# A change to a kernel

A Trainium2 kernel in raw Bass. Each change is traced through the code before it is run; then its result is given, and at the end why.

## The inputs

The reference program's inputs, by name, type and shape:

~~~text
L0_attn_x: float32 [4, 1024, 256]
L0_attn_Wq: float32 [256, 256]
L0_attn_bq: float32 [256]
L0_attn_Wk: float32 [256, 256]
L0_attn_bk: float32 [256]
L0_attn_Wv: float32 [256, 256]
L0_attn_bv: float32 [256]
L0_attn_W1: float32 [256, 256]
L0_attn_b1: float32 [256]
L0_attn_W2: float32 [1024, 256]
L0_attn_b2: float32 [1024]
L0_attn_W3: float32 [256, 1024]
L0_attn_b3: float32 [256]
L0_ffn_Wq: float32 [256, 256]
L0_ffn_Wk: float32 [256, 256]
L0_ffn_Wv: float32 [256, 256]
L0_ffn_Wo: float32 [256, 256]
L0_ffn_g1: float32 [256]
L0_ffn_b1: float32 [256]
L0_ffn_g2: float32 [256]
L0_ffn_b2: float32 [256]
L0_ffn_Wg: float32 [256, 8]
L0_ffn_W1: float32 [8, 256, 128]
L0_ffn_W2: float32 [8, 128, 256]
~~~

## The kernel

This version passes the check below. Parts that the changes do not touch are left out, as marked.

~~~python
from contextlib import ExitStack
import concourse.bass as bass
from concourse import mybir
ACT = mybir.ActivationFunctionType
ALU = mybir.AluOpType
AX = mybir.AxisListType
F32 = mybir.dt.float32
F32R = mybir.dt.float32r
BF16 = mybir.dt.bfloat16
U32 = mybir.dt.uint32
P = 128
B, S, D = 4, 1024, 256
HID = 1024
NH, DK = 16, 16
NE, EH = 8, 128
T = S // P
K = D // P
HALF = 512
C = S // HALF
TH = T // C
M2 = HID // P
# ... lines 22 to 29 stand in the diff
class Signal:
    def __init__(self, ctx, nc, name, per, credit=0):
        self.sem, self.per, self.credit = nc.alloc_semaphore(name), per, credit
    def at(self, b, n, more=0):
        n += self.credit
        assert n > 0
        return b * self.per + more + n
# ... lines 37 to 78 left out
    def tile_stats(self, dve, b, t, src):
        dve.bn_stats(self.stats[:, t, :], src).then_inc(self.stats_done.sem, 1)
    def half_moments(self, dve, b, c):
        dve.wait_ge(self.stats_done.sem, self.stats_done.at(b, TH * c + TH))
        dve.sem_inc(self.stats_seen, 1)
        for t in range(TH * c, TH * c + TH):
            dve.bn_aggr(self.mean_var[:, t, :], self.stats[:, t, :]).then_inc(self.moments_done.sem, 1)
        dve.wait_ge(self.moments_done.sem, self.moments_done.at(b, TH * c + TH))
        dve.tensor_scalar(self.var_eps[:, TH * c:TH * c + TH], self.mean_var[:, TH * c:TH * c + TH, 1],
                          LN_EPS, None, ALU.add).then_inc(self.eps_added.sem, 1)
    def half_rstd(self, pool, b, c):
        pool.wait_ge(self.eps_added.sem, self.eps_added.at(b, c + 1))
        half = slice(TH * c, TH * c + TH)
        pool.tensor_tensor(self.rstd[:, half], self.var_eps[:, half], self.mhalf[:, 0:TH],
                           ALU.pow).then_inc(self.rstd_ready.sem, 1)
    def wait_rstd(self, eng, b, c):
        eng.wait_ge(self.rstd_ready.sem, self.rstd_ready.at(b, c + 1))
    def normalise(self, dve, t, dst, src):
        return dve.tensor_scalar(dst, src, self.mean_var[:, t, 0:1], self.rstd[:, t:t + 1],
                                 ALU.subtract, ALU.mult)
def three_products(pe, out, w, m, first, last):
    pe.matmul(out, w[0], m[0], start=first, stop=False)
    pe.matmul(out, w[0], m[1], start=False, stop=False)
    return pe.matmul(out, w[1], m[0], start=False, stop=last)
def cosine_block(nc, outer, ident, mhalf, x, x1, weights, b_qk, b_v, b_1, b_2, b_3):
    wqk, wv, w1, w2, w3 = weights
    with ExitStack() as ctx:
        def sb(name, shape, dt=F32):
            return ctx.enter_context(nc.sbuf_tensor(name, shape, dt))
        def signal(name, per, credit=0):
            return Signal(ctx, nc, name, per, credit)
# ... lines 110 to 114 left out
        x_res = qk[:, 0:T // 2, :].rearrange("p t (u d) -> p (t u) d", u=2)
        xn = qk[:, T // 2:T, :].rearrange("p t (u d) -> p (t u) d", u=2)
        xT = pair("xT", [P, K, S])
# ... lines 118 to 121 left out
        oT = pair("oT", [P, K, HALF])
# ... lines 123 to 135 left out
        banks = ctx.enter_context(nc.psum_tensor("banks", [P, 8, HALF], F32))
        X, Y = 0, 4
# ... lines 138 to 154 left out
        v_ready = signal("v_ready", T // 2)
# ... lines 156 to 167 left out
        den_inverted = signal("den_inverted", T)
        o_done = signal("o_done", T)
        oT_ready = signal("oT_ready", 2 * K)
        oT_hi = signal("oT_hi", 2 * K)
        oT_lo = signal("oT_lo", 2 * K)
# ... lines 173 to 187 left out
        x1b = x1.rearrange("b (t p) d -> b p t d", p=P)
# ... lines 189 to 200 left out
            def batch(b, last):
                if not last:
                    sp.wait_ge(x_normed.sem, x_normed.at(b, T))
                    load_x(b + 1)
                sp.wait_ge(qkT_ready.sem, qkT_ready.at(b, 4 * K))
                sp.dma_start(x_res, xb[b]).then_inc(xres_loaded.sem, 16)
                for c in range(C):
                    sp.wait_ge(x1_done.sem, x1_done.at(b, TH * c + TH))
                    sp.dma_start(x1b[b, :, TH * c:TH * c + TH, :], tok[:, TH * c:TH * c + TH, :])\
                        .then_inc(x1_stored[c].sem, 16)
# ... lines 211 to 220 left out
            def batch(b, last):
                for c in range(C):
                    pool.wait_ge(floored.sem, floored.at(b, c + 1))
                    half = slice(TH * c, TH * c + TH)
                    pool.tensor_tensor(rnorm[:, half, :], ssq_floor[:, half, :],
                                       mhalf[:, 0:2 * TH].rearrange("p (t u) -> p t u", u=2),
                                       ALU.pow).then_inc(rnorm_ready.sem, 1)
                if not last:
                    for c in range(C):
                        ln_in.half_rstd(pool, b + 1, c)
                for c in range(C):
                    ln_out.half_rstd(pool, b, c)
# ... lines 233 to 345 left out
            def input_rows(b):
                for c in range(C):
                    dve.wait_ge(x_loaded[c].sem, x_loaded[c].at(b, 16))
                    for t in range(TH * c, TH * c + TH):
                        ln_in.tile_stats(dve, b, t, x_in[:, t, :])
                    ln_in.half_moments(dve, b, c)
                for c in range(C):
                    ln_in.wait_rstd(dve, b, c)
                    for t in range(TH * c, TH * c + TH):
                        ln_in.normalise(dve, t, xn[:, t, :], x_in[:, t, :]).then_inc(x_normed.sem, 1)
# ... lines 356 to 415 left out
        def _(pe):
# ... lines 417 to 492 left out
            with pe.Fori(0, B) as b:
# ... lines 494 to 521 left out
                for n in range(4 * K):
                    c, which, k = n // (2 * K), n // K % 2, n % K
# ... lines 524 to 544 left out
def expert_block(nc, ident, mhalf, x1, out, weights, wg_in, cols):
    wqk, wv, wo, w1, w2 = weights
    with ExitStack() as ctx:
        def sb(name, shape, dt=F32):
            return ctx.enter_context(nc.sbuf_tensor(name, shape, dt))
        def signal(name, per, credit=0):
            return Signal(ctx, nc, name, per, credit)
# ... lines 552 to 576 stand in the diff
        neg_lo = sb("neg_lo", [T, 2, P], BF16)
# ... lines 578 to 591 left out
        cwT = sb("cwT", [TH * NE, C, P])
# ... lines 593 to 601 stand in the diff
        ln_o = LayerNorm(ctx, nc, "ln_o", mhalf)
        STEPS, STEP_GAP = 19, 6
        NST, NM, NMT = 2 * T, T + 1, NH * (T + 1)
        consts = nc.alloc_semaphore("b_consts_loaded")
        prepared = nc.alloc_semaphore("b_buffers_prepared")
        taken = {eng: nc.alloc_semaphore(f"wait_taken_{eng}") for eng in ("sp", "pool", "dve", "pe")}
        x1_loaded = [signal(f"b_x1_loaded{c}", 16) for c in range(C)]
        z_done = signal("z_done", T)
        a_normed = signal("a_normed", T)
# ... lines 611 to 613 left out
        f_lo = signal("f_lo", 2 * K, 2)
        NQ = 2 * K * C
        qk_ready = signal("b_qk_ready", NQ)
        part1_done = signal("part1_done", NQ)
# ... lines 618 to 628 stand in the diff
        neg_hi_done = signal("neg_hi_done", NH, 2)
        neg_lo_done = signal("neg_lo_done", NH, 2)
        st_ready = signal("st_ready", NH * NST)
# ... lines 632 to 645 stand in the diff
        xfT_ready = signal("xfT_ready", 2 * K)
# ... lines 647 to 659 left out
        up_done = signal("up_done", C * NE, C * NE)
        up_hi = signal("up_hi", C * NE)
        up_lo = signal("up_lo", C * NE)
        down_ready = signal("down_ready", T)
# ... lines 664 to 670 stand in the diff
        def m_index(q):
# ... lines 672 to 675 left out
        def _(sp):
# ... lines 677 to 692 stand in the diff
                        sp.wait_ge(st_ready.sem, st_ready.at(b, NST * (j + 1), i * HPI * NST))
                        sp.sem_inc(taken["sp"], 1)
# ... lines 695 to 736 stand in the diff
                        sp.wait_ge(cw_spread.sem, cw_spread.at(b, c))
# ... lines 738 to 750 stand in the diff
        def _(pool):
            for sig in (neg_hi_done, neg_lo_done):
                pool.sem_inc(sig.sem, sig.credit)
# ... lines 754 to 766 stand in the diff
                                   neg_hi[:, slot % 2, :]).then_inc(shift_loaded[slot].sem, 16)
            def negate_max(b, i, j, ring):
                slot = j % HPI
                pool.wait_ge(max_read.sem, max_read.at(b, ring, i * HPI * NM))
# ... lines 771 to 782 left out
            def head_values(b, i, j):
                pool.wait_ge(pv_done.sem, pv_done.at(b, 4 * (j - 1), i * HPI * 4))
                pool.sem_inc(taken["pool"], 1)
                first = i * HPI * DK + j * DK
                pool.tensor_copy(vh[:, j % 2, :, 0:DK], v[:, :, bass.ds(first, DK)]).then_inc(vh_ready.sem, 1)
            def heads(b, i, last):
                for j in range(HPI):
                    if not (last and j == HPI - 1):
# ... lines 791 to 807 stand in the diff
                    pool.wait_ge(cw_row_loaded.sem, cw_row_loaded.at(b, 16 * (c + 1)))
                    if c > 0:
                        pool.wait_ge(up_done.sem, up_done.at(b, NE * c))
                    pool.sem_inc(taken["pool"], 1)
# ... lines 812 to 820 stand in the diff
                act.wait_ge(st_ready.sem, st_ready.at(b, NST * j + n + 1, i * HPI * NST))
                if n % 4 == 0:
                    act.wait_ge(pv_done.sem, pv_done.at(b, 4 * j + n // 4 - 3, i * HPI * 4))
# ... lines 824 to 837 stand in the diff
                    c, k = divmod(n, K)
                    act.wait_ge(xT_ready.sem, xT_ready.at(b, n + 1))
                    act.wait_ge(f_lo.sem, f_lo.at(b, n - 1))
                    act.activation(f32[:, n % 2, :], banks[:, X + n, :], ACT.Identity, bias=col["b1"][:, k:k + 1],
                                   scale=col["g1"][:, k:k + 1]).then_inc(f_done.sem, 1)
                    act.wait_ge(f_done.sem, f_done.at(b, n + 1))
                    act.activation(xT[0][:, k, HALF * c:HALF * c + HALF], f32[:, n % 2, :], ACT.Copy)\
                        .then_inc(f_hi.sem, 1)
# ... lines 846 to 866 stand in the diff
                        act.wait_ge(xfT_ready.sem, xfT_ready.at(b, n + 1))
                        act.activation(xf32[:, k, :], banks[:, (X, Y)[c] + k, :], ACT.Identity,
                                       bias=col["b2"][:, k:k + 1], scale=col["g2"][:, k:k + 1]).then_inc(xf_done.sem, 1)
# ... lines 870 to 878 left out
                    for n in range(NE * c, NE * c + NE):
                        act.wait_ge(up_done.sem, up_done.at(b, n + 1))
                        act.activation(hidden[0][:, n % NE, :], f32[:, n % 2, :], ACT.Copy).then_inc(up_hi.sem, 1)
        @block.vector
        def _(dve):
# ... lines 884 to 890 stand in the diff
                dve.wait_ge(neg_lo_done.sem, neg_lo_done.at(b, head - 1, i * HPI))
                dve.tensor_scalar(neg[:, head % 2, :], banks[0:T, 2 * (step % 2), 0:P], -1.0, None, ALU.mult)\
                    .then_inc(max_read.sem, 1)
            def tile_maximum(b, i, head, q, done):
                step = done - 1
# ... lines 896 to 924 stand in the diff
                    dve.tensor_tensor(z[:, t, :], banks[:, (X, Y)[c] + t % 4, 0:D], z[:, t, :], ALU.add)\
                        .then_inc(x2_done.sem, 1)
                    dve.wait_ge(x2_done.sem, x2_done.at(b, t + 1))
                    ln_m.tile_stats(dve, b, t, z[:, t, :])
# ... lines 929 to 938 left out
            def choose_experts(b, c):
                half, done = slice(TH * c, TH * c + TH), STEPS * c
# ... lines 941 to 995 left out
            def block_rows(b, tiles):
                for t in tiles:
                    dve.wait_ge(down_ready.sem, down_ready.at(b, t + 1))
                    dve.tensor_tensor(xn[:, t, :], banks[:, Y + t % 4, 0:D], z[:, t, :], ALU.add)\
                        .then_inc(y_done.sem, 1)
                    dve.wait_ge(y_done.sem, y_done.at(b, t + 1))
                    ln_o.tile_stats(dve, b, t, xn[:, t, :])
            def block_output(b, c):
# ... lines 1004 to 1035 stand in the diff
                    dve.wait_ge(f_hi.sem, f_hi.at(b, n + 1))
                    dve.tensor_tensor(xT[1][:, k, half], f32[:, n % 2, :], xT[0][:, k, half].bitcast(F32),
                                      ALU.subtract).then_inc(f_lo.sem, 1)
                for n in range(NQ + 1):
                    if n < NQ:
# ... lines 1041 to 1054 stand in the diff
                for q in range(T):
                    tile_maximum(b, 0, 1, q, T + 1 + q + 1)
# ... lines 1057 to 1064 stand in the diff
                expert_input_lo(b, 0)
# ... lines 1066 to 1074 left out
                ln_o.half_moments(dve, b, 0)
                expert_hidden(b, 1)
                block_output(b, 0)
# ... lines 1078 to 1092 stand in the diff
                    mm = pe.matmul(banks[:, 2 * pair_of + c, :], q_stack[0:STACK, slot, P * q:P * q + P],
                                   k_stack[0:STACK, slot, HALF * c:HALF * c + HALF], start=True, stop=True)
                mm.then_inc(max_ready.sem, 1)
            def transpose_maxima(b, i, head, done, need):
# ... lines 1097 to 1099 left out
            def transposed_scores(b, i, j, n):
                kt, c, slot = n // C, n % C, j
# ... lines 1102 to 1105 left out
                rows = STACK + SHIFT_ROWS
                pe.matmul(banks[:, ST + n % 2, :], k_stack[0:rows, slot, P * kt:P * kt + P],
                          q_stack[0:rows, slot, HALF * c:HALF * c + HALF], start=True, stop=True)\
                    .then_inc(st_ready.sem, 1)
            def weigh_values(b, i, j, g):
                pe.wait_ge(exp_done.sem, exp_done.at(b, NST * j + 4 * g + 4, i * HPI * NST))
# ... lines 1112 to 1122 stand in the diff
                    base, more = RING_0 + NM * j, not (last and j >= HPI - 2)
# ... lines 1124 to 1143 left out
            def project_attention(b, c):
# ... lines 1145 to 1154 stand in the diff
                pe.wait_ge(x2_done.sem, x2_done.at(b, TH * (c + 1)))
# ... lines 1156 to 1208 left out
            with pe.Fori(0, B) as b:
                for n in range(2 * K):
                    c, k = divmod(n, K)
                    if n == 0:
                        pe.wait_ge(up_done.sem, up_done.at(b, 0))
# ... lines 1214 to 1220 stand in the diff
                    if n == 0:
                        pe.wait_ge(y_done.sem, y_done.at(b, 0))
                    if n < C:
                        pe.wait_ge(f_lo.sem, f_lo.at(b, K * (n + 1)))
                    if n >= 4:
                        pe.wait_ge(rest_done.sem, rest_done.at(b, n - 3))
                    for k in range(K):
                        first = D * which + P * m
# ... lines 1229 to 1249 stand in the diff
                pe.wait_ge(max_read.sem, max_read.at(b, NMT))
                pe.wait_ge(exp_done.sem, exp_done.at(b, NH * NST))
                pe.wait_ge(o_copied.sem, o_copied.at(b, NH))
                project_attention(b, 0)
                project_attention(b, 1)
                expert_input(b, 0)
                gate_rows(b, 0)
# ... lines 1257 to 1265 left out
def build(nc, a, out):
    x = a["x"]
    x1 = nc.dram_tensor("x1_rows", [B, S, D], F32).ap()
    with ExitStack() as ctx:
        ident = ctx.enter_context(nc.sbuf_tensor("ident", [P, P], F32))
        mhalf = ctx.enter_context(nc.sbuf_tensor("minus_half", [P, 2 * T], F32))
        def rows(w):
# ... lines 1273 to 1275 left out
        with nc.cleanup_on_exit(), ExitStack() as inner:
            wqk, wv, w1 = (pair(inner, n, [P, K, w]) for n, w in (("wqk", 2 * D), ("wv", D), ("w1", D)))
# ... lines 1278 to 1282 left out
        with ExitStack() as inner:
            wqk, wv, wo = (pair(inner, n, [P, K, w]) for n, w in (("uqk", 2 * D), ("uv", D), ("uo", D)))
# ... lines 1285 to 1311 left out
~~~

## The check

Each version is built for the chip and then run in the instruction-level simulator with its race detector on. The run must end, and the outputs must be finite and agree with the reference within bounds. A version can fail by a data race, a semaphore race, a deadlock, NaN or inf, wrong values, a read of memory that it has not written, or a refusal by the build. The simulator fills memory that was never written with NaN and refuses most reads of bytes that still belong to an earlier tile.

## Change 1, to the kernel above

~~~diff
--- before.py
+++ after.py
@@ -22,8 +22,10 @@
 LN_EPS = 1e-5
 NORM_FLOOR = 1e-24
 PARTS = 3
-STACK = 6 * DK
+NPOS = 6
+STACK = NPOS * DK
 SHIFT_ROWS = 2
+QUARTER = S // 4
 HPI = 4
 VW = 32
 LAST_M = 9
@@ -552,25 +554,28 @@
         def pair(name, shape):
             return sb(f"{name}_hi", shape, F32R), sb(f"{name}_lo", shape, F32R)
         z = sb("z", [P, T, D])
+        z_next = sb("z_next", [P, T, D])
         xn = sb("xn", [P, T, D])
         cut = pair("cut", [P, NE * HALF])
         xT = [m[:, 0:K * S].rearrange("p (k s) -> p k s", k=K) for m in cut]
-        oT = [m[:, K * S:2 * K * S].rearrange("p (c k s) -> p c k s", c=C, k=K) for m in cut]
+        oT = [m[:, K * S:2 * K * S].rearrange("p (k s) -> p k s", k=K) for m in cut]
         hidden = [m[:, :].rearrange("p (e s) -> p e s", e=NE) for m in cut]
         v = sb("v_rows", [P, T, D])
         vh = sb("v_head", [P, 2, T, VW])
         f32 = sb("f32_b", [P, 2, HALF])
-        parts = sb("parts", [P, 2, PARTS, HALF], BF16)
         q_stack = sb("q_stack", [P, HPI, S], BF16)
         k_stack = sb("k_stack", [P, HPI, S], BF16)
-        probs = sb("probs", [P, 4 * 4, HALF])
+        probs = sb("probs", [P, 2 * T, HALF])
+        parts = probs[:, 0:2 * K * PARTS, :].bitcast(BF16).rearrange("p (n a) s -> p n a s", a=PARTS)
         cw_all = probs[:, 0:8, :].rearrange("p n s -> p (n s)")
         cw_row = probs[:, 8:16, :].rearrange("p n s -> p (n s)")
-        o_out = sb("o_out", [P, 2, HALF])
-        o_in = sb("o_in", [P, 4, K, HALF])
-        xf32 = sb("xf32", [P, K, HALF])
+        o_out = sb("o_out", [P, 2, QUARTER])
+        inv_out = sb("inv_out", [P, 2, QUARTER])
+        o_num = sb("o_num", [P, K, S])
+        o_inv = sb("o_inv", [P, K, S])
+        xf32 = o_num[:, 0, :].rearrange("p (k s) -> p k s", k=K)
+        x_res = o_inv[:, :, :].rearrange("p k (t d) -> p (k t) d", d=D)
         xfT = pair("xfT", [P, K, HALF])
-        x_res = sb("x_res", [P, TH, D])
         maxima = sb("maxima", [P, 2, T])
         neg = sb("neg", [T, 2, P])
         neg_hi = sb("neg_hi", [T, 2, P], BF16)
@@ -593,9 +598,10 @@
         banks = ctx.enter_context(nc.psum_tensor("banks_b", [P, 8, HALF], F32))
         X, Y = 0, 4
         ST, PV = 4, 6
-        q_dram = nc.dram_tensor("q_parts", [B, D, PARTS, S], BF16).ap()
-        k_dram = nc.dram_tensor("k_parts", [B, D, PARTS, S], BF16).ap()
-        o_dram = nc.dram_tensor("o_parts", [B, NH, P, HALF], F32).ap()
+        q_dram = nc.dram_tensor("q_parts", [B, D, NPOS, S], BF16).ap()
+        k_dram = nc.dram_tensor("k_parts", [B, D, NPOS, S], BF16).ap()
+        o_dram = nc.dram_tensor("o_rows", [B, NH, VW, S], F32).ap()
+        inv_dram = nc.dram_tensor("inv_rows", [B, NH, S], F32).ap()
         ln_z = LayerNorm(ctx, nc, "ln_z", mhalf)
         ln_a = LayerNorm(ctx, nc, "ln_a", mhalf)
         ln_m = LayerNorm(ctx, nc, "ln_m", mhalf)
@@ -618,11 +624,12 @@
         rest_done = signal("rest_done", NQ)
         part2_done = signal("part2_done", NQ)
         part3_done = signal("part3_done", NQ)
-        parts_stored = [signal(f"parts_stored{n}", 16 * NQ // 2, 16) for n in range(2)]
+        parts_stored = signal("parts_stored", 16 * 3 * 2 * K)
+        z_copied = signal("z_copied", 1)
         v_ready = signal("b_v_ready", T // 2)
         v_copied = signal("v_copied", T // 2)
         vh_ready = signal("vh_ready", NH)
-        stack_loaded = [signal(f"stack_loaded{n}", 6 * 16 * NH // HPI) for n in range(HPI)]
+        stack_loaded = [signal(f"stack_loaded{n}", 2 * 16 * NH // HPI) for n in range(HPI)]
         shift_loaded = [signal(f"shift_loaded{n}", 2 * 16 * NH // HPI, 32 * (n >= HPI - 2)) for n in range(HPI)]
         max_ready = signal("max_ready", NMT)
         max_read = signal("max_read", NMT, 2)
@@ -632,14 +639,12 @@
         exp_done = signal("exp_done", NH * NST, 2)
         pv_done = signal("pv_done", 4 * NH, 8)
         o_copied = signal("o_copied", NH, 2)
-        o_stored = [signal(f"o_stored{n}", 16 * NH // 2, 16) for n in range(2)]
-        o_loaded = signal("o_loaded", C * 16 * 8)
-        num_summed = signal("num_summed", C)
-        den_summed = signal("den_summed", C)
-        den_inverted = signal("b_den_inverted", C)
-        o_divided = signal("o_divided", C)
-        oT_hi = signal("b_oT_hi", C)
-        oT_lo = signal("b_oT_lo", C)
+        inverted = signal("inverted", NH)
+        o_stored = [signal(f"o_stored{n}", 32 * NH // 2, 32) for n in range(2)]
+        o_loaded = signal("o_loaded", 16 * 2 * K)
+        o_divided = [signal(f"o_divided{k}", C) for k in range(K)]
+        oT_hi = signal("b_oT_hi", K * C)
+        oT_lo = signal("b_oT_lo", K * C)
         wo_ready = signal("wo_ready", T)
         x2_done = signal("x2_done", T)
         m_normed = signal("m_normed", T)
@@ -664,7 +669,7 @@
         y_done = signal("y_done", T, T)
         y_normed = signal("y_normed", T)
         out_done = signal("out_done", T)
-        res_loaded = signal("res_loaded", 16 * C)
+        res_loaded = signal("res_loaded", 16)
         out_stored = [signal(f"out_stored{c}", 16, 16) for c in range(C)]
         x1b = x1.rearrange("b (t p) d -> b p t d", p=P)
         outb = out.rearrange("b (t p) d -> b p t d", p=P)
@@ -677,16 +682,23 @@
             for n in cols:
                 sp.dma_start(col[n][:, :], cols[n]).then_inc(consts, 16)
             sp.dma_start(wg[:, :, :], wg_in.rearrange("(k p) e -> p k e", p=P)).then_inc(consts, 16)
+            def load_x1(b):
+                for c in range(C):
+                    sp.dma_start(z_next[:, TH * c:TH * c + TH, :], x1b[b, :, TH * c:TH * c + TH, :])\
+                        .then_inc(x1_loaded[c].sem, 16)
+            def store_parts(b, m, which):
+                own = parts[:, 2 * m + which, :, :]
+                sources = ((own, own[:, 0:2, :], own[:, 0:1, :]) if which else
+                           (own[:, 0:1, :].to_broadcast([P, 3, S]), own[:, 1:2, :].to_broadcast([P, 2, S]),
+                            own[:, 2:3, :]))
+                sp.wait_ge(part3_done.sem, part3_done.at(b, (2 * m + which + 1) * C))
+                for first, many, src in zip((0, 3, 5), (3, 2, 1), sources):
+                    sp.dma_start((q_dram, k_dram)[which][b, P * m:P * m + P, first:first + many, :], src)\
+                        .then_inc(parts_stored.sem, 16)
             def load_stack(b, slot, row):
-                first = 0
-                for part, many in ((0, 3), (1, 2), (2, 1)):
-                    rows = slice(first, first + DK * many)
-                    sp.dma_start(q_stack[rows, slot, :], q_dram[b, bass.ds(row, DK), part:part + 1, :]
-                                 .rearrange("r p s -> p r s").to_broadcast([many, DK, S]))\
-                        .then_inc(stack_loaded[slot].sem, 16)
-                    sp.dma_start(k_stack[rows, slot, :], k_dram[b, bass.ds(row, DK), 0:many, :]
-                                 .rearrange("r p s -> p r s")).then_inc(stack_loaded[slot].sem, 16)
-                    first += DK * many
+                for stack, rows in ((q_stack, q_dram), (k_stack, k_dram)):
+                    sp.dma_start(stack[0:STACK, slot, :], rows[b, bass.ds(row, DK), :, :]
+                                 .rearrange("r a s -> (r a) s")).then_inc(stack_loaded[slot].sem, 16)
             def heads(b, i, last):
                 for j in range(HPI):
                     if not last:
@@ -695,42 +707,44 @@
                         load_stack(b, j, i * HPI * DK + (HPI + j) * DK)
                     sp.wait_ge(o_copied.sem, o_copied.at(b, j + 1, i * HPI))
                     sp.sem_inc(taken["sp"], 1)
-                    sp.dma_start(o_dram[b, i * HPI + j], o_out[:, j % 2, :]).then_inc(o_stored[j % 2].sem, 16)
-            with sp.Fori(0, B) as b:
-                for c in range(C):
-                    sp.wait_ge(y_done.sem, y_done.at(b, TH * (c + 1) - T))
-                    sp.dma_start(z[:, TH * c:TH * c + TH, :], x1b[b, :, TH * c:TH * c + TH, :])\
-                        .then_inc(x1_loaded[c].sem, 16)
-                for n in range(NQ):
-                    m, which, c = n // (2 * C), n // C % 2, n % C
-                    sp.wait_ge(part3_done.sem, part3_done.at(b, n + 1))
-                    sp.dma_start((q_dram, k_dram)[which][b, P * m:P * m + P, :, HALF * c:HALF * c + HALF],
-                                 parts[:, n % 2, :, :]).then_inc(parts_stored[n % 2].sem, 16)
-                    if n == 2 * C - 1:
-                        for u in range(2):
-                            sp.wait_ge(parts_stored[u].sem, parts_stored[u].at(b, 16 * (n + 1) // 2))
+                    sp.dma_start(o_dram[b, i * HPI + j].rearrange("d (u s) -> u d s", u=4), o_out[:, j % 2, :])\
+                        .then_inc(o_stored[j % 2].sem, 16)
+                    sp.wait_ge(inverted.sem, inverted.at(b, j + 1, i * HPI))
+                    sp.sem_inc(taken["sp"], 1)
+                    sp.dma_start(inv_dram[b, i * HPI + j].rearrange("(u s) -> u s", u=4),
+                                 inv_out[DK:P:VW, j % 2, :]).then_inc(o_stored[j % 2].sem, 16)
+            def load_o(b, k):
+                for u in range(2):
+                    sp.wait_ge(o_stored[u].sem, o_stored[u].at(b, 32 * NH // 2 * (k + 1) // K))
+                sp.sem_inc(taken["sp"], 1)
+                some = slice(NH // K * k, NH // K * (k + 1))
+                sp.dma_start(o_num[:, k, :], o_dram[b, some, 0:DK, :]).then_inc(o_loaded.sem, 16)
+                sp.dma_start(o_inv[:, k, :], inv_dram[b, some, :].rearrange("h (o s) -> h o s", o=1)
+                             .to_broadcast([NH // K, DK, S]))\
+                    .then_inc(o_loaded.sem, 16)
+            def batch(b, last):
+                for m in range(K):
+                    for which in range(2):
+                        store_parts(b, m, which)
+                    if m == 0:
+                        sp.wait_ge(parts_stored.sem, parts_stored.at(b, 16 * 3 * 2))
                         sp.sem_inc(taken["sp"], 1)
                         for slot in range(HPI):
                             load_stack(b, slot, slot * DK)
-                for u in range(2):
-                    sp.wait_ge(parts_stored[u].sem, parts_stored[u].at(b, 16 * NQ // 2))
+                sp.wait_ge(parts_stored.sem, parts_stored.at(b, 16 * 3 * 2 * K))
                 sp.sem_inc(taken["sp"], 1)
+                if not last:
+                    sp.wait_ge(z_copied.sem, z_copied.at(b, 1))
+                    sp.sem_inc(taken["sp"], 1)
+                    load_x1(b + 1)
                 with sp.Fori(0, NH // HPI - 1) as i:
                     heads(b, i, False)
+                load_o(b, 0)
                 heads(b, NH // HPI - 1, True)
-                for u in range(2):
-                    sp.wait_ge(o_stored[u].sem, o_stored[u].at(b, 16 * NH // 2))
-                sp.sem_inc(taken["sp"], 1)
-                for c in range(C):
-                    if c > 0:
-                        sp.wait_ge(oT_lo.sem, oT_lo.at(b, c))
-                    for odd in range(2):
-                        row = VW * (2 * c + odd)
-                        for k in range(K):
-                            some = o_dram[b, NH // K * k:NH // K * (k + 1)]
-                            sp.dma_start(o_in[:, odd, k, :], some[:, row:row + DK, :]).then_inc(o_loaded.sem, 16)
-                            sp.dma_start(o_in[:, 2 + odd, k, :], some[:, row + DK:row + DK + 1, :]
-                                         .to_broadcast([NH // K, DK, HALF])).then_inc(o_loaded.sem, 16)
+                load_o(b, 1)
+                for k in range(K):
+                    sp.wait_ge(o_divided[k].sem, o_divided[k].at(b, C))
+                sp.dma_start(x_res, x1b[b]).then_inc(res_loaded.sem, 16)
                 for c in range(C):
                     sp.wait_ge(cwT_copied.sem, cwT_copied.at(b, c + 1))
                     if c > 0:
@@ -738,13 +752,13 @@
                     sp.dma_start(cw_row[0:1, :].rearrange("o (r p) -> o r p", p=P), cwT[:, c, :])\
                         .then_inc(cw_row_loaded.sem, 16)
                 for c in range(C):
-                    if c > 0:
-                        sp.wait_ge(out_done.sem, out_done.at(b, TH * c))
-                    sp.dma_start(x_res[:, :, :], x1b[b, :, TH * c:TH * c + TH, :]).then_inc(res_loaded.sem, 16)
-                for c in range(C):
                     sp.wait_ge(out_done.sem, out_done.at(b, TH * c + TH))
                     sp.dma_start(outb[b, :, TH * c:TH * c + TH, :], xn[:, TH * c:TH * c + TH, :])\
                         .then_inc(out_stored[c].sem, 16)
+            load_x1(0)
+            with sp.Fori(0, B - 1) as b:
+                batch(b, False)
+            batch(B - 1, True)
             for c in range(C):
                 sp.wait_ge(out_stored[c].sem, out_stored[c].at(B - 1, 16))
         @block.gpsimd
@@ -754,13 +768,11 @@
             pool.memset(q_stack[96:P, :, :], 0.0).then_inc(prepared, 1)
             pool.memset(k_stack[96:P, :, :], 1.0).then_inc(prepared, 1)
             pool.wait_ge(prepared, 2)
-            pool.memset(vh[:, :, :, :], 0.0).then_inc(prepared, 1)
-            pool.wait_ge(prepared, 3)
-            pool.memset(vh[:, :, :, DK:DK + 1], 1.0).then_inc(prepared, 1)
+            pool.memset(vh[:, :, :, :], 1.0).then_inc(prepared, 1)
             pool.iota(lane[:, :, :], [[0, TH], [1, NE]], base=0, channel_multiplier=0,
                       allow_small_or_imprecise_dtypes=True).then_inc(prepared, 1)
             pool.memset(neg_hi[:, :, :], 0.0).then_inc(prepared, 1)
-            pool.wait_ge(prepared, 6)
+            pool.wait_ge(prepared, 5)
             for slot in range(HPI - 2, HPI):
                 for row in (STACK, STACK + 1):
                     pool.dma_start(q_stack[row:row + 1, slot, :].rearrange("o (t p) -> o t p", p=P),
@@ -791,17 +803,26 @@
                         done = RING_0 + NM * j + (3 if not (last and j == HPI - 2) else 1)
                         negate_max(b, i, j + 1, done)
                         head_values(b, i, j + 1)
-            with pool.Fori(0, B) as b:
-                for c in range(C):
-                    ln_z.half_rstd(pool, b, c)
-                for c in range(C):
-                    ln_a.half_rstd(pool, b, c)
+            def divide(b, k, c):
+                half = slice(HALF * c, HALF * c + HALF)
+                pool.wait_ge(o_loaded.sem, o_loaded.at(b, 16 * 2 * (k + 1)))
+                pool.tensor_tensor(o_num[:, k, half], o_num[:, k, half], o_inv[:, k, half], ALU.mult)\
+                    .then_inc(o_divided[k].sem, 1)
+            def input_rows(b):
+                for ln in (ln_z, ln_a):
+                    for c in range(C):
+                        ln.half_rstd(pool, b, c)
+            def batch(b, last):
+                negate_max(b, 0, 0, T + 1)
                 pool.wait_ge(v_copied.sem, v_copied.at(b, T // 2))
                 head_values(b, 0, 0)
-                negate_max(b, 0, 0, T + 1)
                 with pool.Fori(0, NH // HPI - 1) as i:
                     heads(b, i, False)
                 heads(b, NH // HPI - 1, True)
+                for c in range(C):
+                    divide(b, 0, c)
+                if not last:
+                    input_rows(b + 1)
                 for c in range(C):
                     ln_m.half_rstd(pool, b, c)
                 for c in range(C):
@@ -812,9 +833,13 @@
                     pool.partition_broadcast(cw_all, cw_row[0:1, :], channels=P).then_inc(cw_spread.sem, 1)
                 for c in range(C):
                     ln_o.half_rstd(pool, b, c)
+            input_rows(0)
+            with pool.Fori(0, B - 1) as b:
+                batch(b, False)
+            batch(B - 1, True)
         @block.scalar
         def _(act):
-            for sig in (exp_done, o_copied, *parts_stored, *o_stored):
+            for sig in (exp_done, o_copied, *o_stored):
                 act.sem_inc(sig.sem, sig.credit)
             act.wait_ge(consts, 16 * (len(cols) + 1))
             def exponential(b, i, j, n):
@@ -824,14 +849,21 @@
                 act.activation(probs[:, n, :], banks[:, ST + n % 2, :], ACT.Exp).then_inc(exp_done.sem, 1)
             def copy_o(b, i, j):
                 act.wait_ge(pv_done.sem, pv_done.at(b, 4 * (j + 1), i * HPI * 4))
-                act.wait_ge(o_stored[j % 2].sem, o_stored[j % 2].at(b, 16 * (j // 2), i * 16 * HPI // 2))
-                act.activation(o_out[:, j % 2, :], banks[:, PV + j % 2, :], ACT.Copy).then_inc(o_copied.sem, 1)
+                act.wait_ge(o_stored[j % 2].sem, o_stored[j % 2].at(b, 32 * (j // 2), i * 32 * HPI // 2))
+                act.activation(o_out[:, j % 2, :], banks[:, PV + j % 2, 0:QUARTER], ACT.Copy).then_inc(o_copied.sem, 1)
+            def attention_hi(b, k):
+                for c in range(C):
+                    half = slice(HALF * c, HALF * c + HALF)
+                    act.wait_ge(o_divided[k].sem, o_divided[k].at(b, c + 1))
+                    act.activation(oT[0][:, k, half], o_num[:, k, half], ACT.Copy).then_inc(oT_hi.sem, 1)
             def heads(b, i, last):
                 for j in range(HPI):
                     for n in range(NST):
                         exponential(b, i, j, n)
                         if n == 4 and j > 0:
                             copy_o(b, i, j - 1)
+                        if last and j == HPI - 1 and n == 7:
+                            attention_hi(b, 0)
                 copy_o(b, i, HPI - 1)
             with act.Fori(0, B) as b:
                 for n in range(2 * K):
@@ -846,21 +878,22 @@
                 for n in range(NQ):
                     scale = DK ** -0.5 if n // C % 2 == 0 else 1.0
                     act.wait_ge(qk_ready.sem, qk_ready.at(b, n + 1))
-                    act.wait_ge(parts_stored[n % 2].sem, parts_stored[n % 2].at(b, 16 * (n // 2)))
-                    act.activation(parts[:, n % 2, 0, :], banks[:, Y + n % 4, :], ACT.Copy, scale=scale)\
+                    half = slice(HALF * (n % C), HALF * (n % C) + HALF)
+                    act.activation(parts[:, n // C, 0, half], banks[:, Y + n % 4, :], ACT.Copy, scale=scale)\
                         .then_inc(part1_done.sem, 1)
                     act.wait_ge(rest_done.sem, rest_done.at(b, n + 1))
-                    act.activation(parts[:, n % 2, 1, :], f32[:, n % 2, :], ACT.Copy).then_inc(part2_done.sem, 1)
+                    act.activation(parts[:, n // C, 1, half], f32[:, n % 2, :], ACT.Copy).then_inc(part2_done.sem, 1)
                 for n in range(T // 2):
                     act.wait_ge(v_ready.sem, v_ready.at(b, n + 1))
-                    act.activation(v[:, 2 * n:2 * n + 2, :], banks[:, X + n, :].rearrange("p (u d) -> p u d", u=2),
+                    act.activation(v[:, 2 * n:2 * n + 2, :], banks[:, Y + n, :].rearrange("p (u d) -> p u d", u=2),
                                    ACT.Copy).then_inc(v_copied.sem, 1)
+                act.wait_ge(y_done.sem, y_done.at(b, 0))
+                act.activation(z[:, :, :], z_next[:, :, :], ACT.Copy).then_inc(z_copied.sem, 1)
+                act.wait_ge(parts_stored.sem, parts_stored.at(b, 16 * 3 * 2 * K))
                 with act.Fori(0, NH // HPI - 1) as i:
                     heads(b, i, False)
                 heads(b, NH // HPI - 1, True)
-                for c in range(C):
-                    act.wait_ge(o_divided.sem, o_divided.at(b, c + 1))
-                    act.activation(oT[0][:, c, :, :], o_in[:, 1, :, :], ACT.Copy).then_inc(oT_hi.sem, 1)
+                attention_hi(b, 1)
                 for c in range(C):
                     for k in range(K):
                         n = K * c + k
@@ -884,7 +917,7 @@
             for sig in (f_lo, max_read, up_done, y_done):
                 dve.sem_inc(sig.sem, sig.credit)
             dve.wait_ge(consts, 16 * (len(cols) + 1))
-            dve.wait_ge(prepared, 6)
+            dve.wait_ge(prepared, 5)
             def negated_maxima(b, i, head, done):
                 step = done - 1
                 dve.wait_ge(max_ready.sem, max_ready.at(b, done, i * HPI * NM))
@@ -896,29 +929,50 @@
                 dve.wait_ge(max_ready.sem, max_ready.at(b, done, i * HPI * NM))
                 dve.tensor_reduce(maxima[:, head % 2, q:q + 1], banks[:, 2 * (step % 2):2 * (step % 2) + 2, :],
                                   AX.XY, ALU.max).then_inc(max_read.sem, 1)
+            def invert(b, i, j):
+                dve.wait_ge(o_copied.sem, o_copied.at(b, j + 1, i * HPI))
+                dve.wait_ge(o_stored[j % 2].sem, o_stored[j % 2].at(b, 32 * (j // 2), i * 32 * HPI // 2))
+                dve.reciprocal(inv_out[:, j % 2, :], o_out[:, j % 2, :]).then_inc(inverted.sem, 1)
             def heads(b, i, last):
                 for j in range(HPI):
                     base, more = RING_0 + NM * j, not (last and j >= HPI - 2)
                     for q in range(T):
                         if more:
                             tile_maximum(b, i, j + 2, q, base + m_index(q) + 1)
+                        if q == 4 and j > 0 and not (last and j == HPI - 1):
+                            invert(b, i, j - 1)
                         if q == 1 and not (last and j == HPI - 1):
                             negated_maxima(b, i, j + 1, base + (3 if more else 1))
-            def attention_out(b, c):
-                dve.wait_ge(o_loaded.sem, o_loaded.at(b, 16 * 8 * (c + 1)))
-                dve.tensor_tensor(o_in[:, 2, :, :], o_in[:, 2, :, :], o_in[:, 3, :, :], ALU.add)\
-                    .then_inc(den_summed.sem, 1)
-                dve.tensor_tensor(o_in[:, 0, :, :], o_in[:, 0, :, :], o_in[:, 1, :, :], ALU.add)\
-                    .then_inc(num_summed.sem, 1)
-                dve.wait_ge(den_summed.sem, den_summed.at(b, c + 1))
-                dve.reciprocal(o_in[:, 3, :, :], o_in[:, 2, :, :]).then_inc(den_inverted.sem, 1)
-                dve.wait_ge(den_inverted.sem, den_inverted.at(b, c + 1))
-                dve.wait_ge(num_summed.sem, num_summed.at(b, c + 1))
-                dve.tensor_tensor(o_in[:, 1, :, :], o_in[:, 0, :, :], o_in[:, 3, :, :], ALU.mult)\
-                    .then_inc(o_divided.sem, 1)
-                dve.wait_ge(oT_hi.sem, oT_hi.at(b, c + 1))
-                dve.tensor_tensor(oT[1][:, c, :, :], o_in[:, 1, :, :], oT[0][:, c, :, :].bitcast(F32), ALU.subtract)\
-                    .then_inc(oT_lo.sem, 1)
+                if not last:
+                    invert(b, i, HPI - 1)
+            def divide(b, k, c):
+                half = slice(HALF * c, HALF * c + HALF)
+                dve.wait_ge(o_loaded.sem, o_loaded.at(b, 16 * 2 * (k + 1)))
+                dve.tensor_tensor(o_num[:, k, half], o_num[:, k, half], o_inv[:, k, half], ALU.mult)\
+                    .then_inc(o_divided[k].sem, 1)
+            def attention_lo(b, k, c):
+                half = slice(HALF * c, HALF * c + HALF)
+                dve.wait_ge(oT_hi.sem, oT_hi.at(b, C * k + c + 1))
+                dve.tensor_tensor(oT[1][:, k, half], o_num[:, k, half], oT[0][:, k, half].bitcast(F32),
+                                  ALU.subtract).then_inc(oT_lo.sem, 1)
+            def input_rows(b):
+                for c in range(C):
+                    dve.wait_ge(x1_loaded[c].sem, x1_loaded[c].at(b, 16))
+                    for t in range(TH * c, TH * c + TH):
+                        ln_z.tile_stats(dve, b, t, z_next[:, t, :])
+                    ln_z.half_moments(dve, b, c)
+                for c in range(C):
+                    ln_z.wait_rstd(dve, b, c)
+                    for t in range(TH * c, TH * c + TH):
+                        ln_z.normalise(dve, t, z_next[:, t, :], z_next[:, t, :]).then_inc(z_done.sem, 1)
+                    for t in range(TH * c, TH * c + TH):
+                        dve.wait_ge(z_done.sem, z_done.at(b, t + 1))
+                        ln_a.tile_stats(dve, b, t, z_next[:, t, :])
+                    ln_a.half_moments(dve, b, c)
+                for c in range(C):
+                    ln_a.wait_rstd(dve, b, c)
+                    for t in range(TH * c, TH * c + TH):
+                        ln_a.normalise(dve, t, v[:, t, :], z_next[:, t, :]).then_inc(a_normed.sem, 1)
             def second_residual(b, c):
                 for t in range(TH * c, TH * c + TH):
                     dve.wait_ge(wo_ready.sem, wo_ready.at(b, t + 1))
@@ -1004,32 +1058,14 @@
                 ln_o.wait_rstd(dve, b, c)
                 for t in range(TH * c, TH * c + TH):
                     ln_o.normalise(dve, t, xn[:, t, :], xn[:, t, :]).then_inc(y_normed.sem, 1)
-                dve.wait_ge(res_loaded.sem, res_loaded.at(b, 16 * (c + 1)))
+                dve.wait_ge(res_loaded.sem, res_loaded.at(b, 16))
                 for t in range(TH * c, TH * c + TH):
                     dve.wait_ge(y_normed.sem, y_normed.at(b, t + 1))
-                    dve.tensor_tensor(xn[:, t, :], xn[:, t, :], x_res[:, t % TH, :], ALU.add)\
+                    dve.tensor_tensor(xn[:, t, :], xn[:, t, :], x_res[:, t, :], ALU.add)\
                         .then_inc(out_done.sem, 1)
             for sig in out_stored:
                 dve.sem_inc(sig.sem, sig.credit)
-            with dve.Fori(0, B) as b:
-                for c in range(C):
-                    dve.wait_ge(x1_loaded[c].sem, x1_loaded[c].at(b, 16))
-                    for t in range(TH * c, TH * c + TH):
-                        ln_z.tile_stats(dve, b, t, z[:, t, :])
-                    ln_z.half_moments(dve, b, c)
-                for c in range(C):
-                    ln_z.wait_rstd(dve, b, c)
-                    for t in range(TH * c, TH * c + TH):
-                        ln_z.normalise(dve, t, z[:, t, :], z[:, t, :]).then_inc(z_done.sem, 1)
-                    for t in range(TH * c, TH * c + TH):
-                        dve.wait_ge(z_done.sem, z_done.at(b, t + 1))
-                        ln_a.tile_stats(dve, b, t, z[:, t, :])
-                    ln_a.half_moments(dve, b, c)
-                for c in range(C):
-                    ln_a.wait_rstd(dve, b, c)
-                    dve.wait_ge(out_stored[c].sem, out_stored[c].at(b, 0))
-                    for t in range(TH * c, TH * c + TH):
-                        ln_a.normalise(dve, t, xn[:, t, :], z[:, t, :]).then_inc(a_normed.sem, 1)
+            def batch(b, last):
                 for n in range(2 * K):
                     c, k = divmod(n, K)
                     half = slice(HALF * c, HALF * c + HALF)
@@ -1041,14 +1077,18 @@
                         scale = DK ** -0.5 if n // C % 2 == 0 else 1.0
                         if n < 2:
                             dve.wait_ge(f_lo.sem, f_lo.at(b, 2 * K))
+                        else:
+                            dve.wait_ge(part3_done.sem, part3_done.at(b, n - 1))
+                        half = slice(HALF * (n % C), HALF * (n % C) + HALF)
                         dve.wait_ge(part1_done.sem, part1_done.at(b, n + 1))
                         dve.scalar_tensor_tensor(out=f32[:, n % 2, :], in0=banks[:, Y + n % 4, :], scalar=scale,
-                                                 in1=parts[:, n % 2, 0, :], op0=ALU.mult, op1=ALU.subtract)\
+                                                 in1=parts[:, n // C, 0, half], op0=ALU.mult, op1=ALU.subtract)\
                             .then_inc(rest_done.sem, 1)
                     if n > 0:
+                        own = parts[:, (n - 1) // C, :, HALF * ((n - 1) % C):HALF * ((n - 1) % C) + HALF]
                         dve.wait_ge(part2_done.sem, part2_done.at(b, n))
-                        dve.tensor_tensor(parts[:, (n - 1) % 2, 2, :], f32[:, (n - 1) % 2, :],
-                                          parts[:, (n - 1) % 2, 1, :], ALU.subtract).then_inc(part3_done.sem, 1)
+                        dve.tensor_tensor(own[:, 2, :], f32[:, (n - 1) % 2, :], own[:, 1, :], ALU.subtract)\
+                            .then_inc(part3_done.sem, 1)
                 for q in range(T):
                     tile_maximum(b, 0, 0, q, q + 1)
                 negated_maxima(b, 0, 0, T + 1)
@@ -1057,8 +1097,19 @@
                 with dve.Fori(0, NH // HPI - 1) as i:
                     heads(b, i, False)
                 heads(b, NH // HPI - 1, True)
-                attention_out(b, 0)
-                attention_out(b, 1)
+                if not last:
+                    dve.wait_ge(vh_ready.sem, vh_ready.at(b, NH))
+                    input_rows(b + 1)
+                invert(b, NH // HPI - 1, HPI - 2)
+                for c in range(C):
+                    attention_lo(b, 0, c)
+                invert(b, NH // HPI - 1, HPI - 1)
+                for c in range(C):
+                    divide(b, 1, c)
+                for c in range(C):
+                    attention_lo(b, 1, c)
+                for c in range(C):
+                    dve.wait_ge(out_stored[c].sem, out_stored[c].at(b, 0))
                 second_residual(b, 0)
                 expert_input(b, 0)
                 second_residual(b, 1)
@@ -1078,15 +1129,19 @@
                 block_rows(b, range(TH, T))
                 ln_o.half_moments(dve, b, 1)
                 block_output(b, 1)
+            input_rows(0)
+            with dve.Fori(0, B - 1) as b:
+                batch(b, False)
+            batch(B - 1, True)
         @block.tensor
         def _(pe):
             for sig in (pv_done,):
                 pe.sem_inc(sig.sem, sig.credit)
-            pe.wait_ge(prepared, 6)
+            pe.wait_ge(prepared, 5)
             def max_tile(b, i, head, q, done):
                 slot, pair_of = head % HPI, (done - 1) % 2
                 if q == 0:
-                    pe.wait_ge(stack_loaded[slot].sem, stack_loaded[slot].at(b, 96 * (head // HPI + 1), i * 96))
+                    pe.wait_ge(stack_loaded[slot].sem, stack_loaded[slot].at(b, 32 * (head // HPI + 1), i * 32))
                 if done > 2:
                     pe.wait_ge(max_read.sem, max_read.at(b, done - 2, i * HPI * NM))
                 for c in range(C):
@@ -1112,11 +1167,12 @@
                 if g == 0:
                     pe.wait_ge(vh_ready.sem, vh_ready.at(b, j + 1, i * HPI))
                     pe.wait_ge(o_copied.sem, o_copied.at(b, j - 1, i * HPI))
-                for n in range(4 * g, 4 * g + 4):
-                    kt, c = n // C, n % C
-                    row = VW * (2 * c + kt % 2)
-                    mm = pe.matmul(banks[row:row + VW, PV + j % 2, :], vh[:, j % 2, kt, :], probs[:, n, :],
-                                   start=kt < 2, stop=kt >= T - 2)
+                for kt in (2 * g, 2 * g + 1):
+                    for u in range(4):
+                        first = QUARTER * (u % 2)
+                        mm = pe.matmul(banks[VW * u:VW * u + VW, PV + j % 2, 0:QUARTER], vh[:, j % 2, kt, :],
+                                       probs[:, C * kt + u // 2, first:first + QUARTER],
+                                       start=kt == 0, stop=kt == T - 1)
                 mm.then_inc(pv_done.sem, 1)
             def heads(b, i, last):
                 for j in range(HPI):
@@ -1145,10 +1201,10 @@
                 for t in range(TH * c, TH * c + TH):
                     q = t % TH
                     if q == 0:
-                        pe.wait_ge(oT_lo.sem, oT_lo.at(b, c + 1))
+                        pe.wait_ge(oT_lo.sem, oT_lo.at(b, C + c + 1))
                     for k in range(K):
                         mm = three_products(pe, banks[:, (X, Y)[c] + q, 0:D],
-                                            [w[:, c, k, P * q:P * q + P] for w in oT], [m[:, k, :] for m in wo],
+                                            [w[:, k, P * t:P * t + P] for w in oT], [m[:, k, :] for m in wo],
                                             k == 0, k == K - 1)
                     mm.then_inc(wo_ready.sem, 1)
             def expert_input(b, c):
@@ -1214,7 +1270,7 @@
                     pe.wait_ge(a_normed.sem, a_normed.at(b, TH * c + TH))
                     for q in range(TH):
                         mm = pe.transpose(banks[:, X + n, P * q:P * q + P],
-                                          xn[:, TH * c + q, P * k:P * k + P], ident[:, :])
+                                          v[:, TH * c + q, P * k:P * k + P], ident[:, :])
                     mm.then_inc(xT_ready.sem, 1)
                 for n in range(NQ):
                     m, which, c = n // (2 * C), n // C % 2, n % C
@@ -1229,21 +1285,22 @@
                         mm = three_products(pe, banks[:, Y + n % 4, :], [w[:, k, first:first + P] for w in wqk],
                                             [x[:, k, HALF * c:HALF * c + HALF] for x in xT], k == 0, k == K - 1)
                     mm.then_inc(qk_ready.sem, 1)
-                for n in range(T // 2):
-                    for u in range(2):
-                        t = 2 * n + u
-                        for k in range(K):
-                            mm = three_products(pe, banks[:, X + n, D * u:D * u + D],
-                                                [w[:, k, P * t:P * t + P] for w in xT], [m[:, k, :] for m in wv],
-                                                k == 0, k == K - 1)
-                    mm.then_inc(v_ready.sem, 1)
-                pe.wait_ge(v_copied.sem, v_copied.at(b, T // 2))
-                pe.wait_ge(rest_done.sem, rest_done.at(b, NQ))
-                for q in range(T):
-                    max_tile(b, 0, 0, q, q + 1)
+                for t in range(T):
+                    max_tile(b, 0, 0, t, t + 1)
+                    n, u = divmod(t, 2)
+                    if u == 0:
+                        pe.wait_ge(rest_done.sem, rest_done.at(b, NQ - 4 + n + 1))
+                    for k in range(K):
+                        mm = three_products(pe, banks[:, Y + n, D * u:D * u + D],
+                                            [w[:, k, P * t:P * t + P] for w in xT], [m[:, k, :] for m in wv],
+                                            k == 0, k == K - 1)
+                    if u == 1:
+                        mm.then_inc(v_ready.sem, 1)
                 transpose_maxima(b, 0, 0, T + 1, T)
                 for q in range(T):
                     max_tile(b, 0, 1, q, T + 1 + q + 1)
+                pe.wait_ge(v_copied.sem, v_copied.at(b, T // 2))
+                pe.sem_inc(taken["pe"], 1)
                 with pe.Fori(0, NH // HPI - 1) as i:
                     heads(b, i, False)
                 heads(b, NH // HPI - 1, True)
~~~

### Trace

**Step 1. Hunks in order.**
- Constants: NPOS = 6, STACK = 96 as before, QUARTER = 256.
- Buffers: z_next is new. oT becomes [k, s]. parts moves into probs. o_out shrinks and inv_out, o_num, o_inv are new. xf32 aliases o_num[:, 0], x_res aliases o_inv.
- DRAM: q/k rows get six positions; o_rows and inv_rows are new.
- Signals: parts_stored becomes one semaphore, stack_loaded counts 2 DMAs, o_stored counts 32 per head; z_copied, inverted and o_divided[k] are added.
- SP: new loads, stores and batch split.
- Pool: vh memset to 1.0, prepared 5, divide, input_rows one batch ahead.
- ACT: parts, v in banks Y+n, z copy, attention_hi.
- DVE: invert, divide, attention_lo, input_rows ahead, moved out_stored wait.
- PE: four quarter matmuls for PV, v products interleaved with head 0's max tiles, transposes from v.

**Step 2. Space and views.** Removed bytes per partition: parts 6144, o_in 16384, xf32 4096, x_res 4096, and o_out loses 2048. Added: z_next 8192, inv_out 2048, o_num 8192, o_inv 8192. The sum is −6144, so SBUF use falls. parts is probs[:, 0:12] bitcast to [P, 12, 1024] and split into n=4, a=3. The index n // C runs 0..3, matching 2m+which.

**Step 3. Do the stacks still pair the same terms?** For q the positions are p0,p0,p0,p1,p1,p2. For k they are p0,p1,p2,p0,p1,p0. Both stacks load "(r a)", so row 6r+a pairs equal r and a. The products are the old six, and rows 96 and 97 stay the shift rows.

**Step 4. parts_stored.** Each store_parts adds 48; m=0 gives 96, and SP waits for 96 before issuing m=1, so no later DMA can fill the count. The whole batch is 192 = `16 * 3 * 2 * K`. The store waits part3_done (2m+which+1)*C: 2, 4, 6, 8. ACT waits all 192 before any exponential overwrites probs. Against the previous batch's cw_all, PE waits `up_done.at(b, 0)` before the transposes that lead to part 1.

**Step 5. f32 reuse.** For n=2, DVE waits part3_done.at(b, 1), which frees slot 0; ACT's read is covered by part2_done, which part 3 waited on. At n=7 it waits for 6. The final trip n=8 writes part 3 of n=7. Closed.

**Step 6. Banks at the start of heads.** Max tiles use banks 0-3, whose old xT contents PE freed through f_lo at 2 and 4. V goes to Y+n after rest_done 5, 6, 7, 8, which is the last reader of qk tiles 4..7; ACT's part-1 read precedes it through part1_done. A u=1 start clears bits of a finished u=0 group, not data (the Trainium skill's PSUM page). PE waits v_copied before ST and PV reuse banks 4-7. Can this stall? PE's max tile 3 waits on DVE, which has finished its NQ loop without needing v. Pool's negate_max now comes before head_values; it needs DVE's ninth step and PE's transpose, neither of which needs vh.

**Step 7. PV.** For kt=0..7, u=0..3, rows 32u..32u+31 take probs[:, 2kt+u//2, 256(u%2):+256]. Group g covers kt 2g, 2g+1, that is n=4g..4g+3, matching exp_done. Every quadrant gets start at kt=0. first_mm clears the bank only on the quadrants written, so the four starts do not erase each other. vh columns 16..31 are 1.0, so rows 16..31 of each quadrant are denominators. Reciprocals of numerator rows are never exported; an exact zero there is improbable.

**Step 8. o and inverse paths.** o_rows takes partition 32u+d to [d, 256u+s]. inv_out[16:128:32] gives partitions 16, 48, 80, 112, the four denominator rows, and the step lies in dim 0. Each head adds 32 to o_stored[j%2]. At head 2, copy_o waits 32+32 = 64, the credit plus head 0. invert waits the same value before rewriting inv_out, and the inverse DMA waits `inverted`, so reuse of o_out also follows DVE's read. load_o(0) waits 128+32: four heads of each parity. Head 8 could add to that only after copy_o(8) had waited for head 6's completion, so no mixed count meets it. load_o(1) waits 256+32.

**Step 9. Deadlock with invert on DVE?** At q=4 of head j, DVE needs o_copied for j−1. ACT supplies it at n=4 of head j. DVE has already supplied maxima through q=4 and negated_maxima, leaving PE two further max steps. PE's interleave is left out; nothing printed shows ST tile 4 placed after the ninth max step. At the end of a non-last group, ACT's final copy needs only this group's PE work. In the last group, heads 14 and 15 are inverted after input_rows(b+1). copy_o for them needs only heads 12 and 13 stored, whose inverts run at j=1 and j=2. x1(b+1) was issued before the heads. Pool reaches ln_z after divide(0), fed by load_o(0), which SP issues before the last heads. ACT stops at n=7 of head 15 for o_divided[0], but the copy of head 14 has run at n=4. No cycle.

**Step 10. z and v.** SP reloads z_next only after z_copied. ACT's z copy waits y_done.at(b,0) = 8b+8, all earlier z reads. z_next is finished, since PE waited a_normed and ACT waited xT_ready. DVE overwrites v after `vh_ready.at(b, NH)`, the last pool read. ACT's v copy follows PE's transposes through v_ready. Is DVE's later read of z ordered after ACT's copy? In non-last batches z_copied reaches DVE through SP and x1_loaded. In the last batch it rests on a later ACT instruction, attention_hi, through oT_hi; ScalarE is strict FIFO in the skill, though that page does not spell out how the race detector counts it. This remains a small doubt.

**Step 11. Aliases.** x_res is loaded after both o_divided signals reach C, so o_inv has no reader left. Its next overwrite follows SP's out_done wait. xf32 is written after xfT_ready, which follows oT_lo and DVE's last reads of o_num[:, 0]. PE waits oT_lo 3 and 4: k=0 gives 1, 2, and k=1 gives 3, 4, right for token halves 0 and 1. out_stored is now awaited before second_residual, ahead of the xn writes.

**Step 12. Remaining.** prepared counts q, k, vh, iota, neg_hi = 5, and the changed waits say 5. Pool's mult has only SBUF operands. oT as [k, P*t] gives each token tile its columns, and partition 16h+d matches wo's rows.

**Step 13. Weighing.** No failure follows from the printed lines. The riskiest new access is the z copy read in the last batch, closed by ACT order through `oT_hi`. Next is invert's place in DVE's queue, whose PE interleave is not visible. The forecast is a pass.

Verdict before the run: it passes the check (chance of passing: 77 in 100).

### Result

The version passed the check.

## Why change 1 passed

A near version failed with a data race:

~~~text
PsumBankConflict: PSUM bank conflict (core 0): DVE READ(banks_b) and the earlier Activation READ(banks_b) both use PSUM bank 7, partitions 0-31, and nothing orders them: the earlier instruction is Activation instruction #539 and engine DVE is only synchronized with Activation instructions through #538.
Prior Instruction I-4156 : ACT Activation wait:S[o_stored1]>=R[Activation_tmp_4100] out=[dt.float32@o_out_set+256:[[512, 128], [1, 256]]] in=[dt.float32@banks_b_set+3584:[[4096, 128], [1, 256]], 0, 1, 0] func=ActivationFunctionType.Copy  update:S[o_copied]++1
[cut]
~~~

From that version to this one:

~~~diff
--- before.py
+++ after.py
@@ -640,5 +640,5 @@
         pv_done = signal("pv_done", 4 * NH, 8)
         o_copied = signal("o_copied", NH, 2)
-        inverted = signal("inverted", NH, 2)
+        inverted = signal("inverted", NH)
         o_stored = [signal(f"o_stored{n}", 32 * NH // 2, 32) for n in range(2)]
         o_loaded = signal("o_loaded", 16 * 2 * K)
@@ -915,5 +915,5 @@
         @block.vector
         def _(dve):
-            for sig in (f_lo, max_read, up_done, y_done, inverted):
+            for sig in (f_lo, max_read, up_done, y_done):
                 dve.sem_inc(sig.sem, sig.credit)
             dve.wait_ge(consts, 16 * (len(cols) + 1))
@@ -931,7 +931,7 @@
                                   AX.XY, ALU.max).then_inc(max_read.sem, 1)
             def invert(b, i, j):
-                dve.wait_ge(pv_done.sem, pv_done.at(b, 4 * (j + 1), i * HPI * 4))
+                dve.wait_ge(o_copied.sem, o_copied.at(b, j + 1, i * HPI))
                 dve.wait_ge(o_stored[j % 2].sem, o_stored[j % 2].at(b, 32 * (j // 2), i * 32 * HPI // 2))
-                dve.reciprocal(inv_out[:, j % 2, :], banks[:, PV + j % 2, 0:QUARTER]).then_inc(inverted.sem, 1)
+                dve.reciprocal(inv_out[:, j % 2, :], o_out[:, j % 2, :]).then_inc(inverted.sem, 1)
             def heads(b, i, last):
                 for j in range(HPI):
@@ -1168,5 +1168,4 @@
                     pe.wait_ge(vh_ready.sem, vh_ready.at(b, j + 1, i * HPI))
                     pe.wait_ge(o_copied.sem, o_copied.at(b, j - 1, i * HPI))
-                    pe.wait_ge(inverted.sem, inverted.at(b, j - 1, i * HPI))
                 for kt in (2 * g, 2 * g + 1):
                     for u in range(4):
@@ -1309,5 +1308,4 @@
                 pe.wait_ge(exp_done.sem, exp_done.at(b, NH * NST))
                 pe.wait_ge(o_copied.sem, o_copied.at(b, NH))
-                pe.wait_ge(inverted.sem, inverted.at(b, NH))
                 project_attention(b, 0)
                 project_attention(b, 1)
~~~

The easiest place to break is `invert`, which needs the same PV results that ACT copies out of PSUM. `copy_o` reads `banks[:, PV + j % 2, 0:QUARTER]`. This version makes DVE wait `o_copied` for the same head and then read SBUF: `dve.reciprocal(inv_out[:, j % 2, :], o_out[:, j % 2, :])`. In `invert` DVE therefore never touches banks 6 and 7, and PE reuse of them from head to head needs only `o_copied`.

The near version let DVE start from `pv_done` and read the PV bank itself. Its message names DVE READ and Activation READ on bank 7, partitions 0-31, with Activation I-4156, the copy into `o_out`, unordered with it. The DVE instruction is cut from the message and is likely `reciprocal`. The deciding rule stands in the message and in the Trainium skill's PSUM page: two engines on one bank and quadrant must be ordered, two reads included.

The new SBUF sharing is also ordered. The inverse DMA waits `inverted`, and its completion adds the second 16 of each head's 32. `copy_o` waits `32 * (j // 2)` plus the credit of 32 before rewriting `o_out`; at head 2 that is 64, so head 0's rows have been stored and inverted.

The trace in hindsight. The forecast was right. Step 8 did most to decide it: reuse of `o_out` "also follows DVE's read", through `inverted` and `o_stored`. One sentence of step 9 is false as written: ACT's final copy of a non-last group does not need only PE work. `copy_o(b, i, HPI - 1)` also waits `o_stored[1]` for both stores of head j = 1, and the second store waits for DVE's `invert` of that head. DVE runs that `invert` at q = 4 of head j = 2, so the conclusion of no cycle there still stands. The trace never said that `invert` reads SBUF so that ACT and DVE stay apart in banks 6 and 7, which is the fault of the near version. Step 9 rested in part on PE's interleave, which is left out; step 12 took the order of `wo` rows without a printed line. The pass settles for the simulator step 9's deadlock question and step 10's doubt over the z copy in the last batch. It settles neither of them for the chip.

To carry over. When a second engine is given a result that another engine is evacuating from PSUM, check that the two are ordered per bank and quadrant even if both only read. If it reads the SBUF copy instead, check that the copy's next overwrite waits for that reader.
